# A change to a kernel

A Trainium2 kernel in Tile for eight cores. Each change is traced through the code before it is run; then its result is given, and at the end why.

## The inputs

From the reference program:

~~~python
kernel_name = 'mk_flamingo_gated_d2_seqx_r8_4fc3f5'
~~~

The reference program's inputs, by name, type and shape, before any split over the cores:

~~~text
x: bfloat16 [16, 128, 128]
ctx_1024: bfloat16 [16, 120, 128]
g_xattn: bfloat16 [2]
g_ffn: bfloat16 [2]
L0_xattn_Wq: bfloat16 [128, 128]
L0_xattn_bq: bfloat16 [128]
L0_xattn_Wk: bfloat16 [128, 128]
L0_xattn_bk: bfloat16 [128]
L0_xattn_Wv: bfloat16 [128, 128]
L0_xattn_bv: bfloat16 [128]
L0_xattn_Wo: bfloat16 [128, 128]
L0_xattn_bo: bfloat16 [128]
L0_ffn_norm_scale: bfloat16 [128]
L0_ffn_wg: bfloat16 [128, 16]
L0_ffn_bg: bfloat16 [16]
L0_ffn_w1: bfloat16 [16, 128, 256]
L0_ffn_b1: bfloat16 [16, 256]
L0_ffn_w2: bfloat16 [16, 128, 128]
L0_ffn_b2: bfloat16 [16, 128]
L1_xattn_Wq: bfloat16 [128, 128]
L1_xattn_bq: bfloat16 [128]
L1_xattn_Wk: bfloat16 [128, 128]
L1_xattn_bk: bfloat16 [128]
L1_xattn_Wv: bfloat16 [128, 128]
L1_xattn_bv: bfloat16 [128]
L1_ffn_W_exp: bfloat16 [128, 512]
L1_ffn_b_exp: bfloat16 [512]
L1_ffn_up_weights: bfloat16 [9, 256, 2, 2]
L1_ffn_up_bias: bfloat16 [512]
L1_ffn_down_weights: bfloat16 [9, 256, 2, 2]
L1_ffn_W_con: bfloat16 [512, 128]
L1_ffn_b_con: bfloat16 [128]
L1_ffn_down_bias: bfloat16 [128]
~~~

## The kernel

This version passes the check below.

~~~python
import math
import numpy as np
import ml_dtypes
import concourse.bass as bass
from concourse import mybir
ACTF = mybir.ActivationFunctionType
ALU = mybir.AluOpType
AX = mybir.AxisListType
F32 = mybir.dt.float32
BF16 = mybir.dt.bfloat16
CORES = ("core_a", "core_b", "hbm")
S, M, D, E = 128, 120, 128, 16
EPS = 1e-5
BIG = 3.0e38
def input_shard_spec():
    return {"x": (CORES, None, None), "ctx_1024": (CORES, None, None)}
C_ID = 0
C_MASK = 128
C_EROW = 132
C_N = 136
def _consts():
    c = np.zeros((128, C_N), np.float32)
    p = np.arange(128)
    c[p, C_ID + p] = 1
    for i in range(4):
        c[:, C_MASK + i] = (p % 32) // 8 == i
        c[:, C_EROW + i] = p % 32 == i
    return c.astype(ml_dtypes.bfloat16)
def _sel():
    z = np.zeros((64, 28, 128), np.float32)
    p = np.arange(128)
    for k in range(7):
        lo = 2 ** k
        for c in range(2):
            q = p // lo
            m = q % 2 == c
            z[(q // 2)[m], 2 * k + c, p[m]] = 1
            q = p % (2 * lo)
            m = q // lo == c
            z[(q % lo)[m], 14 + 2 * k + c, p[m]] = 1
    return z.reshape(64, 28 * 128).astype(ml_dtypes.bfloat16)
def kernel(tc, ins, outs):
    nc = tc.nc
    out = outs[0]
    cst = nc.inline_tensor(_consts(), name="ctab")
    csel = nc.inline_tensor(_sel(), name="ctab2")
    kclamp = 1.702 * 7.0 / (1.0 + math.exp(-1.702 * 7.0))
    with (
        tc.manual_schedule(),
        tc.tile_pool(name="w", bufs=1) as w,
        tc.tile_pool(name="a", bufs=1) as a,
        tc.tile_pool(name="ps", bufs=1, space=bass.MemoryType.PSUM) as ps,
    ):
        def prep(shape=(128, 512), dt=F32, tag="prep"):
            return ps.tile(list(shape), dt, name=tag, bufs=2 if tag in ("big0", "big1") else 1)
        def small(b, shape=(128, 512), dt=F32):
            return ps.tile(list(shape), dt, name=f"small{b}", bufs=1)
        def big(b, shape=(128, 512)):
            return ps.tile(list(shape), F32, name=f"big{b}", bufs=2)
        def sb(b, shape, dt, name, bufs=1):
            return a.tile(list(shape), dt, name=f"{name}_{b}", bufs=bufs)
        def tile(name, shape, dt=BF16):
            return w.tile(list(shape), dt, name=name)
        def load(t, src, eng=nc.sync):
            eng.dma_start(out=t, in_=src)
        row = lambda n: ins[n].rearrange("(r d) -> r d", d=128)
        colv = lambda n: ins[n].rearrange("(r p) -> p r", p=128)
        x_in = tile("x_in", [128, 2, 128])
        ct = tile("ct", [128, C_N])
        wk, wq, wv, wo = [tile(n, [128, 128]) for n in ("wk", "wq", "wv", "wo")]
        ctx = tile("ctx", [128, 2, 128])
        cols = tile("cols", [128, 14])
        brow = tile("brow", [1, 3, 128])
        gat = tile("gat", [128, 4])
        wg = tile("wg", [128, 16])
        bg = tile("bg", [128, 16])
        w1 = tile("w1", [128, E, 256])
        w2 = tile("w2", [128, E, 128])
        b2 = tile("b2", [16, 128])
        zs = tile("zs", [64, 28, 128])
        ut = tile("ut", [64, 16 * 127])
        dt_ = tile("dt_", [64, 16 * 127])
        uv = tile("uv", [128, 2, 2, 4])
        dv = tile("dv", [128, 2, 2, 4])
        wexp = tile("wexp", [128, 512])
        wcon = tile("wcon", [128, 4, 128])
        wq1, wk1, wv1 = [tile(n, [128, 128]) for n in ("wq1", "wk1", "wv1")]
        brow2 = tile("brow2", [2, 128])
        upw = ins["L1_ffn_up_weights"].rearrange("k q a b -> k (q a b)")
        dnw = ins["L1_ffn_down_weights"].rearrange("k q a b -> k (q a b)")
        uoff = [16 * (2 ** k - 1) for k in range(7)]
        doff = [sum(2 ** (10 - q) for q in range(k)) for k in range(7)]
        w1d = ins["L0_ffn_w1"].rearrange("e h d -> h e d")
        ones = tile("ones", [128, 128])
        nc.vector.memset(ones[:], 1.0)
        hot = tile("hot", [128, 512])
        nc.gpsimd.memset(hot[:], 1.0)
        def heat(n, cols=512, tag="spare"):
            heater = prep((128, 512), F32, tag)
            for _ in range(n):
                nc.tensor.matmul(heater[:, 0:cols], hot[:, 0:128], hot[:, 0:cols], start=True, stop=True)
        load(x_in[:], ins["x"].rearrange("b s d -> s b d"))
        load(ct[:], cst[:, :])
        load(wk[:], ins["L0_xattn_Wk"][:, :])
        load(ctx[:M], ins["ctx_1024"].rearrange("b s d -> s b d"))
        load(wq[:], ins["L0_xattn_Wq"][:, :])
        load(cols[:, 1:2], colv("L0_xattn_bk"))
        load(cols[:, 0:1], colv("L0_xattn_bq"))
        load(wv[:], ins["L0_xattn_Wv"][:, :])
        load(wo[:], ins["L0_xattn_Wo"][:, :])
        load(wk1[:], ins["L1_xattn_Wk"][:, :])
        load(wq1[:], ins["L1_xattn_Wq"][:, :])
        load(cols[:, 4:5], colv("L1_xattn_bk"))
        load(cols[:, 3:4], colv("L1_xattn_bq"))
        load(gat[:, 0:2], ins["g_xattn"].rearrange("(a e) -> a e", a=1).broadcast_to([128, 2]))
        load(gat[:, 2:4], ins["g_ffn"].rearrange("(a e) -> a e", a=1).broadcast_to([128, 2]))
        load(cols[:, 13:14], colv("L0_xattn_bv"))
        load(brow[:, 1], row("L0_xattn_bo"))
        load(wv1[:], ins["L1_xattn_Wv"][:, :])
        load(brow[:, 2], row("L1_xattn_bv"))
        for t in range(2):
            load(uv[:, t], upw[7 + t].rearrange("(n o f) -> o n f", n=2, f=4))
        for t in range(2):
            load(dv[:, t], dnw[7 + t].rearrange("(n o f) -> o n f", n=2, f=4))
        zsd = csel[:, :].rearrange("p (z q) -> p z q", q=128)
        load(zs[:, 0:14], zsd[:, 0:14])
        def up_load(k, eng):
            f = 4 * 2 ** k
            nn = 2 ** (6 - k)
            load(ut[0:nn, uoff[k]:uoff[k] + 4 * f].rearrange("n (j f) -> n j f", j=4),
                 upw[k].rearrange("(j n f) -> n j f", j=4, f=f), eng)
        for k in range(3):
            up_load(k, nc.sync)
        load(cols[:, 2:3], colv("L0_ffn_norm_scale"))
        b1z = tile("b1z", [128, 256])
        nc.vector.memset(b1z[:], 0.0)
        for c in range(2):
            load(b1z[64 * c:64 * c + 16], ins["L0_ffn_b1"][:, :])
        load(wg[:], ins["L0_ffn_wg"][:, :])
        load(bg[:], ins["L0_ffn_bg"].rearrange("(a e) -> a e", a=1).broadcast_to([128, 16]))
        load(w1[:, 0:4], w1d[:, 0:4])
        load(w1[:, 4:10], w1d[:, 4:10])
        load(w1[:, 10:16], w1d[:, 10:16])
        load(b2[:], ins["L0_ffn_b2"][:, :])
        load(w2[:], ins["L0_ffn_w2"].rearrange("e h d -> h e d"))
        def down_load(k, eng):
            r = 2 ** k
            nn = 2 ** (8 - k)
            load(dt_[0:r, doff[k]:doff[k] + 4 * nn].rearrange("r (n f) -> r n f", n=nn),
                 dnw[k].rearrange("(n r f) -> r n f", n=nn, f=4), eng)
        load(wexp[:], ins["L1_ffn_W_exp"][:, :])
        load(zs[:, 14:28], zsd[:, 14:28])
        for k in range(7):
            down_load(k, nc.sync)
        def late_loads():
            load(cols[:, 9:13], colv("L1_ffn_b_exp"))
            load(wcon[:], ins["L1_ffn_W_con"].rearrange("(j o) d -> o j d", j=4))
        def last_loads():
            load(cols[:, 5:9], colv("L1_ffn_up_bias"))
            load(brow2[0:1], row("L1_ffn_b_con"))
            load(brow2[1:2], row("L1_ffn_down_bias"))
        mhalf = tile("mhalf", [128, 2], F32)
        nc.vector.memset(mhalf[:], -0.5)
        epsv = tile("epsv", [128, 2], F32)
        nc.vector.memset(epsv[:, 0:1], EPS)
        nc.vector.memset(epsv[:, 1:2], EPS * EPS / (1.0 + EPS))
        warm = tile("warm", [128, 4], F32)
        nc.scalar.activation(warm[:, 0:1], mhalf[:, 0:1], ACTF.Exp)
        negm = [tile(f"negm{b}", [128, 4, 32]) for b in range(2)]
        lpad = [tile(f"lpad{b}", [128, 20], F32) for b in range(2)]
        vaug = [tile(f"vaug{b}", [128, E, 9]) for b in range(2)]
        for b in range(2):
            nc.gpsimd.memset(negm[b][:], 0.0)
            nc.gpsimd.memset(vaug[b][:], 1.0)
            nc.gpsimd.memset(lpad[b][:], BIG)
        for k in (6, 5, 4):
            up_load(k, nc.gpsimd)
        def transpose(outp, in_, k=128):
            nc.tensor.transpose(outp, in_, ct[:k, C_ID:C_ID + k])
        def ln_stats(b, xt, tag, n=1):
            st = sb(b, [128, 6], F32, "st" + tag)
            mv = sb(b, [128, 2], F32, "mv" + tag)
            v = sb(b, [128, n], F32, "v" + tag)
            nc.vector.bn_stats(st[:], xt)
            nc.vector.bn_aggr(mv[:], st[:])
            nc.vector.tensor_tensor(v[:], mv[:, 1:2].broadcast_to([128, n]), epsv[:, 0:n], ALU.add)
            return mv, v
        def rpow(b, v, tag, n=1):
            r = sb(b, [128, n], F32, "r" + tag)
            nc.gpsimd.tensor_tensor(r[:], v[:], mhalf[:, 0:n], ALU.pow)
            return r
        def center(b, xt, mv, r, tag):
            xn = sb(b, [128, 128], BF16, "xn" + tag)
            nc.vector.tensor_scalar(xn[:], xt, mv[:, 0:1], r, op0=ALU.subtract, op1=ALU.mult)
            return xn
        def tsmall(b, t):
            p = small(b, (128, 128), BF16)
            transpose(p[:], t[:])
            return p
        x1, base, x2, x3 = [None] * 2, [None] * 2, [None] * 2, [None] * 2
        wT = tile("wT", [128, 4, 128])
        vec = tile("vec", [128, 3], F32)
        ctxT = tile("ctxT", [128, 2, M])
        kbd = [tile(f"kbd{b}", [128, 4, M]) for b in range(2)]
        tg = tile("tg", [128, 4], F32)
        mask = ct[:, C_MASK:C_MASK + 4].unsqueeze(2).broadcast_to([128, 4, M])
        mv, v, r1, xn1, xnT, qT = [None] * 2, [None] * 2, [None] * 2, [None] * 2, [None] * 2, [None] * 2
        for b in range(2):
            mv[b], v[b] = ln_stats(b, x_in[:, b], "1")
            r1[b] = rpow(b, v[b], "1")
        heat(6, 512)
        pw = prep((128, 128), BF16)
        transpose(pw[:], wk[:])
        nc.vector.tensor_copy(wT[:, 0], pw[:])
        for b in range(2):
            xn1[b] = center(b, x_in[:, b], mv[b], r1[b][:], "1")
        pc = prep((128, 2, 128), BF16, "big1")
        for b in range(2):
            nc.tensor.transpose(pc[:, b, 0:M], ctx[:M, b], ct[:M, C_ID:C_ID + M])
        nc.scalar.copy(ctxT[:], pc[:, :, 0:M])
        p = tsmall(0, xn1[0])
        xnT[0] = sb(0, [128, 128], BF16, "xnT")
        nc.scalar.copy(xnT[0][:], p[:])
        pw = prep((128, 128), BF16)
        transpose(pw[:], wq[:])
        nc.scalar.copy(wT[:, 1], pw[:])
        pk = prep((128, 2, M), F32, "big1")
        nc.tensor.matmul(pk[:], wT[:, 0], ctxT[:], start=True, stop=True)
        p = tsmall(1, xn1[1])
        xnT[1] = sb(1, [128, 128], BF16, "xnT")
        nc.scalar.copy(xnT[1][:], p[:])
        nc.vector.tensor_copy(vec[:, 0:2], cols[:, 0:2])
        nc.vector.scalar_tensor_tensor(kbd[0][:], pk[:, 0].unsqueeze(1).broadcast_to([128, 4, M]), vec[:, 1:2], mask,
                                       op0=ALU.add, op1=ALU.mult)
        kT1 = tile("kT1", [128, M])
        nc.scalar.activation(kT1[:], pk[:, 1], ACTF.Identity, bias=vec[:, 1:2])
        up_load(3, nc.gpsimd)
        nc.gpsimd.tensor_tensor(kbd[1][:], kT1[:].unsqueeze(1).broadcast_to([128, 4, M]), mask, ALU.mult)
        def query_mm(b):
            pq = small(b, (128, 128))
            nc.tensor.matmul(pq[:], wT[:, 1], xnT[b][:], start=True, stop=True)
            return pq
        def query(b, pq):
            qT[b] = sb(b, [128, 128], BF16, "qT")
            nc.vector.tensor_scalar(qT[b][:], pq[:], vec[:, 0:1], 8.0 ** -0.5, op0=ALU.add, op1=ALU.mult)
        def max_mm(b, j, tag):
            rr = slice(32 * j, 32 * j + 32)
            s1 = prep((128, 4, M), F32, tag)
            nc.tensor.matmul(s1[:].rearrange("p i k -> p (i k)"), qT[b][rr], kbd[b][rr].rearrange("p i k -> p (i k)"),
                             start=True, stop=True)
            return s1
        def max_red(b, j, s1):
            nc.vector.tensor_reduce(negm[b][:, j, 0:4], s1[:], axis=AX.X, op=ALU.max, negate=True)
        nT, pT = [None] * 2, [None] * 2
        def max_t(b, eng):
            pn = tsmall(b, negm[b][:].rearrange("p j c -> p (j c)").unsqueeze(1)[:, 0])
            nT[b] = sb(b, [128, 128], BF16, "nT")
            (nc.scalar.copy if eng else nc.vector.tensor_copy)(nT[b][:], pn[:])
            pT[b] = sb(b, [128, 4, 4, 128], BF16, "pT")
        def prob_mm(b, js, tags):
            s2 = [prep((128, 512), F32, t) for t in tags]
            for i in range(4):
                for j, s in zip(js, s2):
                    rr = slice(32 * j, 32 * j + 32)
                    o = s[:M, i * 128:i * 128 + 128]
                    nc.tensor.matmul(o, kbd[b][rr, i], qT[b][rr], start=True, stop=False)
                    nc.tensor.matmul(o, ct[rr, C_EROW + i:C_EROW + i + 1].broadcast_to([32, M]), nT[b][rr],
                                     start=False, stop=True)
            return s2
        def prob_exp(b, j, s):
            nc.scalar.activation(pT[b][:M, j].rearrange("p i q -> p (i q)"), s[:M], ACTF.Exp)
        po = [None] * 2
        def pv_mm(b, hs):
            if hs[0] == 0:
                po[b] = small(b, (128, E, 9))
            for h in hs:
                nc.tensor.matmul(po[b][:, h], pT[b][:M, h // 4, h % 4], vaug[b][:M, h], start=True, stop=True)
        obs = [None] * 2
        def attn_o(b):
            rec = sb(b, [128, E], F32, "rec")
            nc.vector.reciprocal(rec[:], po[b][:, :, 8])
            ob = obs[b] = sb(b, [128, E, 8], BF16, "ob")
            nc.vector.tensor_tensor(ob[:], po[b][:, :, 0:8], rec[:].unsqueeze(2).broadcast_to([128, E, 8]), ALU.mult)
        def attn_w(b):
            pot = small(b, (128, 128), BF16)
            transpose(pot[:], obs[b][:].rearrange("p h d -> p (h d)"))
            oT = sb(b, [128, 128], BF16, "oT")
            nc.vector.tensor_copy(oT[:], pot[:])
            px = small(b, (128, 128))
            nc.tensor.matmul(px[:], oT[:], wT[:, 3], start=True, stop=True)
            return px
        def attn_x(b, px):
            x1[b] = tile(f"x1_{b}", [128, 128], F32)
            nc.vector.scalar_tensor_tensor(x1[b][:], px[:], tg[:, 0:1], xr[:, b], op0=ALU.mult, op1=ALU.add)
        ident4 = ct[:, C_ID:C_ID + 128].unsqueeze(1).broadcast_to([128, 4, 128])
        cu = tile("cu", [128, 2, 2, 2, 2])
        cd = tile("cd", [128, 2, 2, 2, 2])
        dgu = tile("dgu", [128, 4, 4, 128])
        dgd = tile("dgd", [128, 4, 4, 128])
        def diag_u(j, eng):
            eng.tensor_tensor(dgu[:, j], ident4,
                              cu[:, j // 2, j % 2].rearrange("p a b -> p (a b)").unsqueeze(2).broadcast_to([128, 4, 128]),
                              ALU.mult)
        def diag_d(i, eng):
            eng.tensor_tensor(dgd[:, i], ident4,
                              cd[:, i // 2, i % 2].rearrange("p a b -> p (a b)").unsqueeze(2).broadcast_to([128, 4, 128]),
                              ALU.mult)
        def coef_up():
            for j1 in range(2):
                for j0 in range(2):
                    nc.gpsimd.tensor_tensor(
                        cu[:, j1, j0],
                        uv[:, 1].rearrange("p i0 (i1 c) -> p c i1 i0", c=2)[:, j1],
                        uv[:, 0].rearrange("p n (i0 c) -> p n c i0", c=2)[:, j1, j0].unsqueeze(1).broadcast_to([128, 2, 2]),
                        ALU.mult)
        fu = [None, None]
        fuo = [8 * (2 ** k - 1) for k in range(7)]
        fus = tile("fus", [128, 1016])
        def sel_up(ks):
            if ks[0] == 0:
                fu[0], fu[1] = bank((128, 504)), bank()
            for k in ks:
                nn, lo = 2 ** (6 - k), 2 ** k
                dst = fu[1][:, 0:512] if k == 6 else fu[0][:, fuo[k]:fuo[k] + 8 * lo]
                src = ut[0:nn, uoff[k]:uoff[k] + 16 * lo].rearrange("n (j r w c) -> n c j w r", j=4, w=2, c=2)
                for c in range(2):
                    nc.tensor.matmul(dst.rearrange("p (j w r) -> p j w r", j=4, w=2), zs[0:nn, 2 * k + c], src[:, c],
                                     start=(c == 0), stop=(c == 1))
        xn2T = [tile(f"xn2T{b}", [128, 128]) for b in range(2)]
        gT = [tile(f"gT{b}", [16, 128]) for b in range(2)]
        gbc = [tile(f"gbc{b}", [128, E, 128]) for b in range(2)]
        mv2, r2 = [None] * 2, [None] * 2
        def moe_const():
            nc.vector.tensor_scalar(vec[:, 2:3], cols[:, 2:3], (1.0 + EPS) ** -0.5, None, op0=ALU.mult)
            b1o = b1z[64:80, 1:256:2]
            nc.vector.tensor_scalar(b1o, b1o, 1.0, None, op0=ALU.add)
        v2s = [None] * 2
        def ln2_ops(b):
            st = sb(b, [128, 6], F32, "st2")
            mv2[b] = sb(b, [128, 2], F32, "mv2")
            v2 = v2s[b] = sb(b, [128, 2], F32, "v2")
            r2[b] = sb(b, [128, 2], F32, "r2")
            nc.vector.bn_stats(st[:], x1[b][:])
            yield
            nc.vector.bn_aggr(mv2[b][:], st[:])
            yield
            nc.vector.tensor_tensor(v2[:], mv2[b][:, 1:2].broadcast_to([128, 2]), epsv[:], ALU.add)
            nc.gpsimd.tensor_tensor(r2[b][:, 1:2], v2[:, 1:2], mhalf[:, 0:1], ALU.pow)
        def ln2_a(b):
            for _ in ln2_ops(b):
                pass
            return v2s[b]
        def ln2_p(b, v2):
            nc.gpsimd.tensor_tensor(r2[b][:, 0:1], v2[:, 0:1], mhalf[:, 0:1], ALU.pow)
        def ln2_b(b):
            xn = center(b, x1[b][:], mv2[b], r2[b][:, 1:2], "2")
            return tsmall(b, xn)
        def ln2_c(b, p, eng):
            if eng:
                nc.scalar.activation(xn2T[b][:], p[:], ACTF.Copy, scale=vec[:, 2:3])
            else:
                nc.vector.tensor_scalar(xn2T[b][:], p[:], vec[:, 2:3], None, op0=ALU.mult)
        nmx, sel, th = [None] * 2, [None] * 2, [None] * 2
        def router_l(b):
            pl = small(b, (128, 16))
            nc.tensor.matmul(pl[:], xn2T[b][:], wg[:], start=True, stop=True)
            return pl
        mx = [None] * 2
        def router_a(b, pl):
            lp = lpad[b]
            nc.vector.tensor_tensor(lp[:, 0:16], pl[:], bg[:], ALU.add)
            yield
            mx[b] = sb(b, [128, 8], F32, "mx")
            nc.vector.max(mx[b][:], lp[:])
            yield
            nmx[b] = sb(b, [128, 1], F32, "nmx")
            nc.vector.tensor_scalar(nmx[b][:], mx[b][:, 4:5], -0.5, None, op0=ALU.mult)
        def router_s(b):
            lp = lpad[b]
            rep = sb(b, [128, 20], F32, "rep")
            nc.vector.match_replace(rep[:], mx[b][:], lp[:], -BIG)
            sel[b] = sb(b, [128, 16], F32, "sel")
            nc.vector.tensor_tensor(sel[b][:], rep[:, 0:16], lp[:, 0:16], ALU.not_equal)
        def router_t(b):
            th[b] = sb(b, [128, 16], F32, "th")
            nc.scalar.activation(th[b][:], lpad[b][:, 0:16], ACTF.Tanh, bias=nmx[b][:], scale=0.5)
        def router_c(b, pg):
            nc.vector.tensor_copy(gT[b][:], pg[:])
            gscr = nc.dram_tensor(f"gscr{b}", [16, 128], BF16)
            nc.sync.dma_start(out=gscr[:, :], in_=gT[b][:])
            nc.sync.dma_start(out=gbc[b][:], in_=gscr[:, :].rearrange("(a e) t -> a e t", a=1).broadcast_to([128, 16, 128]))
        def ffn_base_a(b):
            xf = sb(b, [128, 128], F32, "xf")
            nc.gpsimd.tensor_scalar(xf[:], x1[b][:], mv2[b][:, 0:1], r2[b][:, 0:1], op0=ALU.subtract, op1=ALU.mult)
            return xf
        def ffn_base_b(b, xf):
            base[b] = tile(f"base{b}", [128, 128], F32)
            nc.vector.scalar_tensor_tensor(base[b][:], xf[:], tg[:, 2:3], x1[b][:], op0=ALU.mult, op1=ALU.add)
        py, vs = [None] * 2, [[None] * 4 for _ in range(2)]
        hs, sas, ubs = {}, {}, {}
        cycle = ["big1", "big1", "spare", "prep", "big0", "big0"]
        turn = [0]
        def bank(shape=(128, 512), dt=F32):
            turn[0] += 1
            return prep(shape, dt, cycle[(turn[0] - 1) % 6])
        def h_bias(b, q):
            hs[b, q] = [bank(), bank()]
            for c, h in enumerate(hs[b, q]):
                o = C_ID + 64 * c + 4 * q
                nc.tensor.matmul(h[:], b1z[64 * c:64 * c + 64, c:256:2],
                                 ct[64 * c:64 * c + 64, o:o + 4].unsqueeze(2).broadcast_to([64, 4, 128]),
                                 start=True, stop=False)
        def h_mm(b, q, c):
            for ei in range(4):
                nc.tensor.matmul(hs[b, q][c][:, ei * 128:ei * 128 + 128], w1[:, 4 * q + ei, c:256:2], xn2T[b][:],
                                 start=False, stop=(ei == 3))
        def h_all(b, q):
            h_bias(b, q)
            for c in range(2):
                h_mm(b, q, c)
        def silu(b, q):
            sas[b, q] = sb(b, [128, 512], BF16, "sa", 4)
            nc.scalar.activation(sas[b, q][:], hs[b, q][0][:], ACTF.Silu, scale=1.702)
        def lin(b, q):
            ubs[b, q] = sb(b, [128, 512], BF16, "ub", 4)
            nc.scalar.copy(ubs[b, q][:], hs[b, q][1][:])
        def glu_ops(b, q):
            sc = sb(b, [128, 512], BF16, "sc", 2)
            nc.vector.tensor_scalar(sc[:], sas[b, q][:], kclamp, 1.0 / 1.702, op0=ALU.min, op1=ALU.mult)
            yield
            u = sb(b, [128, 512], BF16, "u", 2)
            nc.vector.tensor_scalar(u[:], ubs[b, q][:], -6.0, 8.0, op0=ALU.max, op1=ALU.min)
            yield
            vs[b][q] = sb(b, [128, 512], BF16, "v", 4)
            nc.vector.tensor_tensor(vs[b][q][:], sc[:], u[:], ALU.mult)
        def glu(b, q):
            for _ in glu_ops(b, q):
                pass
        def moe_y0(b):
            py[b] = small(b, (128, 128))
            nc.tensor.matmul(py[b][:], gT[b][:], b2[:], start=True, stop=False)
        ss = {}
        def moe_s(b, q, eng=nc.vector):
            ss[b, q] = sb(b, [128, 512], BF16, "s", 4)
            eng.tensor_tensor(ss[b, q][:], vs[b][q][:], gbc[b][:, 4 * q:4 * q + 4].rearrange("p e t -> p (e t)"), ALU.mult)
        def moe_y(b, q, last=False):
            for ei in range(4):
                nc.tensor.matmul(py[b][:], ss[b, q][:, ei * 128:ei * 128 + 128], w2[:, 4 * q + ei],
                                 start=False, stop=(last and ei == 3))
        def moe_x(b):
            x2[b] = tile(f"x2_{b}", [128, 128])
            nc.vector.scalar_tensor_tensor(x2[b][:], py[b][:], tg[:, 2:3], base[b][:], op0=ALU.mult, op1=ALU.add)
        gcur = [None]
        def path_up(ks):
            for k in ks:
                lo = 2 ** k
                t = tile(f"g{k}", [128, 4, 2, lo])
                g = fus[:, 0:8].rearrange("p (j l) -> p j l", j=4) if k == 1 else gcur[0]
                nc.gpsimd.tensor_tensor(
                    t[:], fus[:, fuo[k]:fuo[k] + 8 * lo].rearrange("p (j w l) -> p j w l", j=4, w=2),
                    g.unsqueeze(2).broadcast_to([128, 4, 2, lo]), ALU.mult)
                gcur[0] = t[:].rearrange("p j w l -> p j (w l)")
        gbs = [None] * 2
        def router_ops(b):
            dn = sb(b, [128, 16], F32, "dn")
            nc.vector.tensor_scalar(dn[:], th[b][:], -1.0, 1.0, op0=ALU.mult, op1=ALU.add)
            nu = sb(b, [128, 16], F32, "nu")
            nc.vector.scalar_tensor_tensor(nu[:], th[b][:], 1.0, sel[b][:], op0=ALU.add, op1=ALU.mult)
            rd = sb(b, [128, 16], F32, "rd")
            nc.vector.reciprocal(rd[:], dn[:])
            yield
            gs = sb(b, [128, 16], F32, "gs")
            sm = sb(b, [128, 1], F32, "sm")
            nc.vector.scalar_tensor_tensor(gs[:], nu[:], 1.0, rd[:], op0=ALU.mult, op1=ALU.mult, accum_out=sm[:])
            yield
            rs = sb(b, [128, 1], F32, "rs")
            nc.vector.reciprocal(rs[:], sm[:])
            yield
            gbs[b] = sb(b, [128, 16], BF16, "gb")
            nc.vector.tensor_scalar(gbs[b][:], gs[:], rs[:], None, op0=ALU.mult)
        def weave(*gens):
            gens = list(gens)
            while gens:
                for g in list(gens):
                    if next(g, gens) is gens:
                        gens.remove(g)
        def router_b2(b):
            pg = small(b, (16, 128), BF16)
            transpose(pg[:], gbs[b][:])
            return pg
        def h_group(b, q):
            h_all(b, q)
            silu(b, q)
            lin(b, q)
        k1 = tile("k1", [128, 2, M])
        cq = tile("cq", [128, 2, M], F32)
        wqc = tile("wqc", [128, 128])
        wqm = tile("wqm", [128, 1], F32)
        wqj = tile("wqj", [128, 128])
        v1 = tile("v1", [128, 2, 128])
        AT = tile("AT", [128, 128])
        kq = tile("kq", [128, 1], F32)
        kqb = tile("kqb", [128, 1])
        wv1T = tile("wv1T", [128, 128])
        def l1_center():
            nc.scalar.activation(wqj[:], wq1[:], ACTF.Copy, scale=-1.0 / 128, accum_out=wqm[:])
            nc.scalar.activation(wqc[:], wq1[:], ACTF.Identity, bias=wqm[:])
        def l1_kv_a():
            ps_ = small(0, (128, 132))
            pa, pb = ps_[:, 0:128], ps_[:, 128:132]
            nc.tensor.matmul(pa, wk1[:], wqc[:], start=True, stop=True)
            nc.tensor.matmul(pb[:, 0:1], wqc[:], cols[:, 4:5], start=True, stop=True)
            nc.tensor.matmul(pb[:, 1:2], wk1[:], cols[:, 3:4], start=True, stop=True)
            nc.scalar.copy(AT[:], pa)
            nc.scalar.copy(kq[:], pb[:, 0:1])
            nc.scalar.copy(kqb[:], pb[:, 1:2])
        def l1_kv_t():
            pvt = small(1, (128, 128), BF16)
            transpose(pvt[:], wv1[:])
            nc.scalar.copy(wv1T[:], pvt[:])
        def l1_k_mm():
            pk1 = prep((128, 2, 256), F32, "big0")
            nc.tensor.matmul(pk1[:, 0, 0:2 * M], AT[:], ctxT[:].rearrange("p b k -> p (b k)"), start=True, stop=True)
            nc.tensor.matmul(pk1[:, 1, 0:2 * M], kqb[:].broadcast_to([128, 128]),
                             ctxT[:].rearrange("p b k -> p (b k)"), start=True, stop=True)
            nc.scalar.activation(k1[:].rearrange("p b k -> p (b k)"), pk1[:, 0, 0:2 * M], ACTF.Identity, bias=kq[:])
            nc.scalar.copy(cq[:].rearrange("p b k -> p (b k)"), pk1[:, 1, 0:2 * M])
        def l1_v_mm():
            pv1 = prep((128, 2, 128), F32, "big0")
            for b in range(2):
                nc.tensor.matmul(pv1[:M, b], ones[0:1, 0:M], brow[:, 2], start=True, stop=False)
                nc.tensor.matmul(pv1[:M, b], ctxT[:, b], wv1T[:], start=False, stop=True)
            nc.scalar.copy(v1[:M], pv1[:M])
        fds = tile("fds", [128, 1016])
        fdo = [sum(2 ** (9 - q) for q in range(k)) for k in range(7)]
        def sel_down():
            fd = [bank((128, 512)), bank((128, 504))]
            for k in range(7):
                r, nn = 2 ** k, 2 ** (8 - k)
                dst = fd[0][:, 0:512] if k == 0 else fd[1][:, fdo[k] - 512:fdo[k] - 512 + 2 * nn]
                src = dt_[0:r, doff[k]:doff[k] + 4 * nn].rearrange("r (n w c) -> r w n c", w=2, c=2)
                for rw in range(2):
                    nc.tensor.matmul(dst.rearrange("p (n c) -> p n c", c=2), zs[0:r, 14 + 2 * k + rw], src[:, rw],
                                     start=(rw == 0), stop=(rw == 1))
            nc.scalar.copy(fds[:, 0:512], fd[0][:])
            nc.scalar.copy(fds[:, 512:1016], fd[1][:])
        hcur = [fds[:, fdo[6]:fdo[6] + 8]]
        def path_down():
            for k in range(5, -1, -1):
                nn = 2 ** (8 - k)
                t = tile(f"h{k}", [128, nn, 2])
                nc.gpsimd.tensor_tensor(
                    t[:], fds[:, fdo[k]:fdo[k] + 2 * nn].rearrange("p (n c) -> p n c", c=2),
                    hcur[0].unsqueeze(2).broadcast_to([128, nn, 2]), ALU.mult)
                hcur[0] = t[:].rearrange("p n c -> p (n c)")
        def coef_down():
            d7 = dv[:, 0].rearrange("p n (w c) -> p w n c", w=2)
            d8 = dv[:, 1].rearrange("p n (w c) -> p w n c", w=2)
            for i1 in range(2):
                nc.gpsimd.tensor_tensor(cd[:, i1], d7, d8[:, i1].unsqueeze(3).broadcast_to([128, 2, 2, 2]), ALU.mult)
        wup = tile("wup", [128, 4, 128])
        wdn = tile("wdn", [128, 4, 128])
        ubias = tile("ubias", [128, 4])
        wexpT = tile("wexpT", [128, 4, 128])
        PT = tile("PT", [128, 4, 128])
        wc = tile("wc", [128, 4, 128])
        gb_ = tile("gb_", [128, 4], F32)
        def fold_up_t():
            pe = bank((128, 4, 128), BF16)
            for j in range(4):
                transpose(pe[:, j], wexp[:, j * 128:j * 128 + 128])
            nc.scalar.copy(wexpT[:], pe[:])
        def fold_up_a():
            pp_ = bank((128, 4, 128))
            pgb = bank((128, 4))
            for j in range(4):
                nc.tensor.matmul(pp_[:, j], gcur[0][:, j], wexpT[:, j], start=True, stop=True)
                nc.tensor.matmul(pgb[:, j:j + 1], gcur[0][:, j], cols[:, 9 + j:10 + j], start=True, stop=True)
            nc.scalar.copy(PT[:], pp_[:])
            nc.scalar.copy(gb_[:], pgb[:])
        def fold_up_b():
            pwu = bank()
            for j in range(4):
                nc.tensor.matmul(pwu[:], PT[:, j], dgu[:, j].rearrange("p i o -> p (i o)"), start=(j == 0), stop=(j == 3))
            nc.scalar.copy(wup[:].rearrange("p j o -> p (j o)"), pwu[:])
        def fold_up_c():
            tb = tile("tb", [128, 4, 4], F32)
            nc.gpsimd.tensor_tensor(tb[:], cu[:].rearrange("p a b c d -> p (c d) (a b)"),
                                    gb_[:].unsqueeze(1).broadcast_to([128, 4, 4]), ALU.mult)
            t1 = tile("tb1", [128, 4, 2], F32)
            nc.gpsimd.tensor_tensor(t1[:], tb[:, :, 0:2], tb[:, :, 2:4], ALU.add)
            t2 = tile("tb2", [128, 4], F32)
            nc.gpsimd.tensor_tensor(t2[:], t1[:, :, 0], t1[:, :, 1], ALU.add)
            nc.gpsimd.tensor_tensor(ubias[:], t2[:], cols[:, 5:9], ALU.add)
        def fold_down_a():
            pwc = bank((128, 4, 128))
            for j in range(4):
                for i in range(4):
                    nc.tensor.matmul(pwc[:, j], dgd[:, i, j], wcon[:, i], start=(i == 0), stop=(i == 3))
            nc.scalar.copy(wc[:], pwc[:])
        def fold_down_b():
            pwd = bank((128, 4, 128))
            h = hcur[0].rearrange("p (j i) -> p j i", j=4)
            for j in range(4):
                nc.tensor.matmul(pwd[:, j], h[:, j], wc[:, j], start=True, stop=True)
            nc.scalar.copy(wdn[:], pwd[:])
        B2 = range(2)
        st3 = [None] * 2
        psc, pr, ssum = [None] * 2, [None] * 2, [None] * 2
        st4 = [None] * 2
        def l1_scores(b, p):
            xT = sb(b, [128, 128], BF16, "xT3")
            nc.vector.tensor_copy(xT[:], p[:])
            psc[b] = small(b, (128, M))
            nc.tensor.matmul(psc[b][:], xT[:], k1[:, b], start=True, stop=True)
        def l1_stats(b):
            _, v_ = ln_stats(b, x2[b][:], "3")
            st3[b] = rpow(b, v_, "3")
        def l1_probs(b):
            sc = sb(b, [128, M], F32, "scr")
            nc.vector.scalar_tensor_tensor(sc[:], psc[b][:], st3[b][:], cq[:, b], op0=ALU.mult, op1=ALU.add)
            nm = sb(b, [128, 1], F32, "nm")
            nc.vector.tensor_reduce(nm[:], sc[:], axis=AX.X, op=ALU.max, negate=True)
            pr[b] = sb(b, [128, M], BF16, "pr")
            ssum[b] = sb(b, [128, 1], F32, "ssum")
            nc.scalar.activation(pr[b][:], sc[:], ACTF.Exp, bias=nm[:], accum_out=ssum[b][:])
        def l1_out(b):
            pp = small(b, (128, 128), BF16)
            transpose(pp[:M], pr[b][:])
            prT = sb(b, [128, 128], BF16, "prT")
            nc.vector.tensor_copy(prT[:M], pp[:M])
            rs = sb(b, [128, 1], F32, "rs1")
            nc.vector.reciprocal(rs[:], ssum[b][:])
            rg = sb(b, [128, 1], F32, "rg")
            nc.vector.tensor_scalar(rg[:], rs[:], tg[:, 1:2], None, op0=ALU.mult)
            pos = small(b, (128, 128))
            nc.tensor.matmul(pos[:], prT[:M], v1[:M, b], start=True, stop=True)
            return pos, rg
        def l1_x(b, pos, rg):
            x3[b] = tile(f"x3_{b}", [128, 128], F32)
            nc.vector.scalar_tensor_tensor(x3[b][:], pos[:], rg[:], x2[b][:], op0=ALU.mult, op1=ALU.add)
            mv_, v_ = ln_stats(b, x3[b][:], "4")
            st4[b] = mv_, rpow(b, v_, "4")
        every = [tile(f"every{b}", [128, 8, 128]) for b in B2]
        mine = [tile(f"mine{b}", [128, 128]) for b in B2]
        ubT = tile("ubT", [128, 128])
        nc.gpsimd.memset(ubT[:], 0.0)
        ph, gl = [None] * 2, [None] * 2
        def ffn_bias():
            pu = bank((4, 128), BF16)
            transpose(pu[:], ubias[:])
            nc.scalar.copy(ubT[0:4], pu[:])
        def ffn_up0(b):
            ph[b] = bank()
            nc.tensor.matmul(ph[b][:], ubT[:], ct[:, C_ID:C_ID + 4].unsqueeze(2).broadcast_to([128, 4, 128]),
                             start=True, stop=False)
        def ffn_t(b):
            p = tsmall(b, center(b, x3[b][:], st4[b][0], st4[b][1][:], "4"))
            xT = sb(b, [128, 128], BF16, "xT4")
            nc.vector.tensor_copy(xT[:], p[:])
            return xT
        def ffn_up(b, xT):
            for i in range(4):
                nc.tensor.matmul(ph[b][:, i * 128:i * 128 + 128], wup[:, i], xT[:], start=False, stop=(i == 3))
            gl[b] = sb(b, [128, 4, 128], BF16, "gl")
            nc.scalar.activation(gl[b][:].rearrange("p i t -> p (i t)"), ph[b][:], ACTF.Gelu)
        def ffn_down(b):
            pf = small(b, (128, 128))
            nc.tensor.matmul(pf[:], ones[0:2, 0:128], brow2[:], start=True, stop=False)
            for i in range(4):
                nc.tensor.matmul(pf[:], gl[b][:, i], wdn[:, i], start=False, stop=(i == 3))
            nc.vector.scalar_tensor_tensor(mine[b][:], pf[:], tg[:, 3:4], x3[b][:], op0=ALU.mult, op1=ALU.add)
        pq0 = query_mm(0)
        pq1 = query_mm(1)
        query(0, pq0)
        query(1, pq1)
        heat(2)
        s = {}
        for j, t in enumerate(("big0", "big0", "big1", "big1")):
            s[0, j] = max_mm(0, j, t)
        max_red(0, 0, s[0, 0])
        max_red(0, 1, s[0, 1])
        pw = prep((128, 2, 128), BF16)
        transpose(pw[:, 0], wv[:])
        transpose(pw[:, 1], wo[:])
        nc.scalar.copy(wT[:, 2:4], pw[:])
        heat(2, 512, "small1")
        s[1, 0] = max_mm(1, 0, "big0")
        pv = prep((128, 2, 128), F32)
        for b in range(2):
            nc.tensor.matmul(pv[:M, b], ctxT[:, b], wT[:, 2], start=True, stop=True)
        for b in range(2):
            nc.scalar.copy(vaug[b][:M, :, 0:8], pv[:M, b].rearrange("p (h d) -> p h d", d=8))
        max_red(0, 2, s[0, 2])
        s[1, 1] = max_mm(1, 1, "big0")
        nc.scalar.activation(tg[:], gat[:], ACTF.Tanh)
        pb = prep((128, 128), F32, "spare")
        nc.tensor.matmul(pb[:], cols[:, 13:14].broadcast_to([128, 128]), wT[:, 3], start=True, stop=False)
        nc.tensor.matmul(pb[:], ones[0:1, 0:128], brow[:, 1], start=False, stop=True)
        max_red(0, 3, s[0, 3])
        tgo = tile("tgo", [128, 128], F32)
        xr = tile("xr", [128, 2, 128], F32)
        s[1, 2] = max_mm(1, 2, "big1")
        nc.scalar.activation(tgo[:], pb[:], ACTF.Copy, scale=tg[:, 0:1])
        for b in range(2):
            nc.gpsimd.tensor_tensor(xr[:, b], tgo[:], x_in[:, b], ALU.add)
        heat(1, 512, "small1")
        max_red(1, 0, s[1, 0])
        max_t(0, 1)
        l1_center()
        s[1, 3] = max_mm(1, 3, "big1")
        heat(1, 512, "small1")
        e0 = prob_mm(0, (0, 1), ("spare", "prep"))
        max_red(1, 1, s[1, 1])
        e0 += prob_mm(0, (2, 3), ("big0", "big0"))
        for j in range(2):
            prob_exp(0, j, e0[j])
        l1_kv_a()
        heat(1, 512, "small1")
        max_red(1, 2, s[1, 2])
        max_red(1, 3, s[1, 3])
        max_t(1, 0)
        heat(1, 512, "big1")
        e1 = prob_mm(1, (0, 1), ("big1", "big1"))
        for j in range(2, 4):
            prob_exp(0, j, e0[j])
        pv_mm(0, range(0, 8))
        pv_mm(0, range(8, 16))
        e1 += prob_mm(1, (2, 3), ("spare", "prep"))
        for j in range(4):
            prob_exp(1, j, e1[j])
        l1_kv_t()
        l1_k_mm()
        nc.scalar.activation(warm[:, 1:2], mhalf[:, 0:1], ACTF.Silu)
        coef_up()
        for j in range(4):
            diag_u(j, nc.gpsimd)
        coef_down()
        diag_d(0, nc.gpsimd)
        moe_const()
        attn_o(0)
        px0 = attn_w(0)
        heat(1, 512, "big0")
        pv_mm(1, range(16))
        l1_v_mm()
        turn[0] = 0
        h_bias(0, 0)
        attn_x(0, px0)
        v20 = ln2_a(0)
        diag_d(1, nc.gpsimd)
        diag_d(2, nc.gpsimd)
        attn_o(1)
        heat(1, 512, "big0")
        p = ln2_b(0)
        px1 = attn_w(1)
        ln2_c(0, p, 0)
        attn_x(1, px1)
        pl0 = router_l(0)
        for c in range(2):
            h_mm(0, 0, c)
        weave(ln2_ops(1), router_a(0, pl0))
        v21 = v2s[1]
        silu(0, 0)
        router_t(0)
        router_s(0)
        lin(0, 0)
        h_group(0, 1)
        p = ln2_b(1)
        ln2_c(1, p, 1)
        weave(router_ops(0), glu_ops(0, 0))
        h_group(0, 2)
        pl1 = router_l(1)
        pg0 = router_b2(0)
        router_c(0, pg0)
        weave(router_a(1, pl1))
        router_t(1)
        router_s(1)
        glu(0, 1)
        h_group(0, 3)
        weave(router_ops(1), glu_ops(0, 2))
        diag_d(3, nc.gpsimd)
        ln2_p(0, v20)
        xf0 = ffn_base_a(0)
        ln2_p(1, v21)
        xf1 = ffn_base_a(1)
        sel_up(range(7))
        nc.scalar.copy(fus[:, 0:504], fu[0][:])
        nc.scalar.copy(fus[:, 504:1016], fu[1][:])
        path_up(range(1, 7))
        h_group(1, 0)
        h_group(1, 1)
        pg1 = router_b2(1)
        glu(0, 3)
        router_c(1, pg1)
        late_loads()
        glu(1, 0)
        h_group(1, 2)
        glu(1, 1)
        sel_down()
        path_down()
        h_group(1, 3)
        last_loads()
        nc.scalar.activation(warm[:, 2:3], mhalf[:, 0:1], ACTF.Exp)
        ffn_base_b(0, xf0)
        ffn_base_b(1, xf1)
        moe_y0(0)
        for q in range(4):
            moe_s(0, q)
            moe_y(0, q, q == 3)
        glu(1, 2)
        moe_x(0)
        glu(1, 3)
        fold_up_t()
        l1_stats(0)
        p = tsmall(0, x2[0])
        fold_down_a()
        l1_scores(0, p)
        fold_up_a()
        fold_up_c()
        moe_y0(1)
        for q in range(4):
            moe_s(1, q)
            moe_y(1, q, q == 3)
        l1_probs(0)
        moe_x(1)
        fold_up_b()
        o0 = l1_out(0)
        l1_stats(1)
        l1_scores(1, tsmall(1, x2[1]))
        l1_x(0, *o0)
        fold_down_b()
        ffn_bias()
        ffn_up0(0)
        ffn_up0(1)
        l1_probs(1)
        nc.scalar.activation(warm[:, 3:4], mhalf[:, 0:1], ACTF.Gelu)
        xT0 = ffn_t(0)
        o1 = l1_out(1)
        ffn_up(0, xT0)
        l1_x(1, *o1)
        xT1 = ffn_t(1)
        ffn_down(0)
        ffn_up(1, xT1)
        ffn_down(1)
        od = out.rearrange("(r t) (u v) d -> t r u (v d)", t=2, v=8)
        with tc.collective(replica_groups=[list(range(8))], shared_outs=[every[0][:], every[1][:]], sems=2) as cc:
            incs = []
            for b in B2:
                incs.append(cc.remote_dma_broadcast_einops(every[b][:], mine[b][:], remote_sem=cc.sems[b],
                                                           repeat="R (u v) f -> S (R u) v f", sizes={"v": 8}))
            for b in B2:
                cc.wait_inc(cc.sems[b], incs[b], acquire=[every[b][:]])
        for b in B2:
            nc.sync.dma_start(out=od[b], in_=every[b][:].rearrange("p v d -> p (v d)"))
~~~

## The check

Each version is built for the chip and then run in the instruction-level simulator with its race detector on. The run must end, and the outputs must be finite and agree with the reference within bounds. A version can fail by a data race, a semaphore race, a deadlock, NaN or inf, wrong values, a read of memory that it has not written, or a refusal by the build. The simulator fills memory that was never written with NaN and refuses most reads of bytes that still belong to an earlier tile. Tile gives a tile its slot at its first write; tiles of one tag take their slots in the order in which the code first writes them, while other ready work may be reordered; a deadlock over slots is found when the kernel is built. The race detector takes semaphore waits and drains, with what follows from them, as order. Queue order serves between TensorE's matmuls and transposes, except in the row-tile case below; on another engine it does not order a compute instruction's write after an earlier compute instruction's read, whatever the distance. It also counts as data races, when nothing orders them, two engines on one PSUM bank and 32-partition quadrant, reads included; two matmuls from different row tiles of one tiling mode into one bank and quadrant; and two Pool instructions in which different Q7 cores both read or both write the same 16 partitions, the cores being counted from each operand's start partition. A wait on an engine's compute instruction covers its earlier compute instructions. Most reads of SBUF or PSUM bytes last written under another tensor's name are refused, padding included.

## Change 1, to the kernel above

~~~diff
--- before.py
+++ after.py
@@ -152,18 +152,18 @@
         load(zs[:, 14:28], zsd[:, 14:28])
         for k in range(7):
             down_load(k, nc.sync)
-        def late_loads():
-            load(cols[:, 9:13], colv("L1_ffn_b_exp"))
-            load(wcon[:], ins["L1_ffn_W_con"].rearrange("(j o) d -> o j d", j=4))
-        def last_loads():
-            load(cols[:, 5:9], colv("L1_ffn_up_bias"))
-            load(brow2[0:1], row("L1_ffn_b_con"))
-            load(brow2[1:2], row("L1_ffn_down_bias"))
+        load(cols[:, 9:13], colv("L1_ffn_b_exp"))
+        load(wcon[:], ins["L1_ffn_W_con"].rearrange("(j o) d -> o j d", j=4))
+        load(cols[:, 5:9], colv("L1_ffn_up_bias"))
+        load(brow2[0:1], row("L1_ffn_b_con"))
+        load(brow2[1:2], row("L1_ffn_down_bias"))
         mhalf = tile("mhalf", [128, 2], F32)
         nc.vector.memset(mhalf[:], -0.5)
         epsv = tile("epsv", [128, 2], F32)
         nc.vector.memset(epsv[:, 0:1], EPS)
         nc.vector.memset(epsv[:, 1:2], EPS * EPS / (1.0 + EPS))
+        onef = tile("onef", [128, 1], F32)
+        nc.vector.memset(onef[:], 1.0)
         warm = tile("warm", [128, 4], F32)
         nc.scalar.activation(warm[:, 0:1], mhalf[:, 0:1], ACTF.Exp)
         negm = [tile(f"negm{b}", [128, 4, 32]) for b in range(2)]
@@ -281,9 +281,15 @@
             nc.vector.reciprocal(rec[:], po[b][:, :, 8])
             ob = obs[b] = sb(b, [128, E, 8], BF16, "ob")
             nc.vector.tensor_tensor(ob[:], po[b][:, :, 0:8], rec[:].unsqueeze(2).broadcast_to([128, E, 8]), ALU.mult)
-        def attn_w(b):
+        def attn_w(b, fill):
+            pot = attn_w1(b)
+            fill()
+            return attn_w2(b, pot)
+        def attn_w1(b):
             pot = small(b, (128, 128), BF16)
             transpose(pot[:], obs[b][:].rearrange("p h d -> p (h d)"))
+            return pot
+        def attn_w2(b, pot):
             oT = sb(b, [128, 128], BF16, "oT")
             nc.vector.tensor_copy(oT[:], pot[:])
             px = small(b, (128, 128))
@@ -330,8 +336,11 @@
         gT = [tile(f"gT{b}", [16, 128]) for b in range(2)]
         gbc = [tile(f"gbc{b}", [128, E, 128]) for b in range(2)]
         mv2, r2 = [None] * 2, [None] * 2
+        b2s = tile("b2s", [16, 128])
         def moe_const():
             nc.vector.tensor_scalar(vec[:, 2:3], cols[:, 2:3], (1.0 + EPS) ** -0.5, None, op0=ALU.mult)
+            nc.vector.tensor_scalar(tgs[:], tg[:, 2:3], gscale, None, op0=ALU.mult)
+            nc.scalar.activation(b2s[:], b2[:], ACTF.Copy, scale=1.0 / gscale)
             b1o = b1z[64:80, 1:256:2]
             nc.vector.tensor_scalar(b1o, b1o, 1.0, None, op0=ALU.add)
         v2s = [None] * 2
@@ -389,13 +398,14 @@
             gscr = nc.dram_tensor(f"gscr{b}", [16, 128], BF16)
             nc.sync.dma_start(out=gscr[:, :], in_=gT[b][:])
             nc.sync.dma_start(out=gbc[b][:], in_=gscr[:, :].rearrange("(a e) t -> a e t", a=1).broadcast_to([128, 16, 128]))
-        def ffn_base_a(b):
-            xf = sb(b, [128, 128], F32, "xf")
-            nc.gpsimd.tensor_scalar(xf[:], x1[b][:], mv2[b][:, 0:1], r2[b][:, 0:1], op0=ALU.subtract, op1=ALU.mult)
-            return xf
-        def ffn_base_b(b, xf):
+        def ffn_base(b):
+            ln2_p(b, v2s[b])
+            k = sb(b, [128, 3], F32, "bk")
+            nc.gpsimd.tensor_tensor(k[:, 0:1], r2[b][:, 0:1], tg[:, 2:3], ALU.mult)
+            nc.gpsimd.tensor_tensor(k[:, 1:2], k[:, 0:1], onef[:], ALU.add)
+            nc.gpsimd.tensor_tensor(k[:, 2:3], k[:, 0:1], mv2[b][:, 0:1], ALU.mult)
             base[b] = tile(f"base{b}", [128, 128], F32)
-            nc.vector.scalar_tensor_tensor(base[b][:], xf[:], tg[:, 2:3], x1[b][:], op0=ALU.mult, op1=ALU.add)
+            nc.gpsimd.tensor_scalar(base[b][:], x1[b][:], k[:, 1:2], k[:, 2:3], op0=ALU.mult, op1=ALU.subtract)
         py, vs = [None] * 2, [[None] * 4 for _ in range(2)]
         hs, sas, ubs = {}, {}, {}
         cycle = ["big1", "big1", "spare", "prep", "big0", "big0"]
@@ -418,27 +428,27 @@
             h_bias(b, q)
             for c in range(2):
                 h_mm(b, q, c)
+        lscale = kclamp / 8.0
+        gscale = 1.0 / (1.702 * lscale)
+        tgs = tile("tgs", [128, 1], F32)
         def silu(b, q):
-            sas[b, q] = sb(b, [128, 512], BF16, "sa", 4)
-            nc.scalar.activation(sas[b, q][:], hs[b, q][0][:], ACTF.Silu, scale=1.702)
+            sas[b, q] = sb(b, [128, 2, 512], BF16, "sa", 4)
+            nc.scalar.activation(sas[b, q][:, 0], hs[b, q][0][:], ACTF.Silu, scale=1.702)
         def lin(b, q):
-            ubs[b, q] = sb(b, [128, 512], BF16, "ub", 4)
-            nc.scalar.copy(ubs[b, q][:], hs[b, q][1][:])
+            nc.scalar.activation(sas[b, q][:, 1], hs[b, q][1][:], ACTF.Copy, scale=lscale)
         def glu_ops(b, q):
-            sc = sb(b, [128, 512], BF16, "sc", 2)
-            nc.vector.tensor_scalar(sc[:], sas[b, q][:], kclamp, 1.0 / 1.702, op0=ALU.min, op1=ALU.mult)
+            cl = sb(b, [128, 2, 512], BF16, "cl", 2)
+            nc.vector.tensor_scalar(cl[:], sas[b, q][:], -6.0 * lscale, kclamp, op0=ALU.max, op1=ALU.min)
             yield
-            u = sb(b, [128, 512], BF16, "u", 2)
-            nc.vector.tensor_scalar(u[:], ubs[b, q][:], -6.0, 8.0, op0=ALU.max, op1=ALU.min)
             yield
             vs[b][q] = sb(b, [128, 512], BF16, "v", 4)
-            nc.vector.tensor_tensor(vs[b][q][:], sc[:], u[:], ALU.mult)
+            nc.vector.tensor_tensor(vs[b][q][:], cl[:, 0], cl[:, 1], ALU.mult)
         def glu(b, q):
             for _ in glu_ops(b, q):
                 pass
         def moe_y0(b):
             py[b] = small(b, (128, 128))
-            nc.tensor.matmul(py[b][:], gT[b][:], b2[:], start=True, stop=False)
+            nc.tensor.matmul(py[b][:], gT[b][:], b2s[:], start=True, stop=False)
         ss = {}
         def moe_s(b, q, eng=nc.vector):
             ss[b, q] = sb(b, [128, 512], BF16, "s", 4)
@@ -449,7 +459,7 @@
                                  start=False, stop=(last and ei == 3))
         def moe_x(b):
             x2[b] = tile(f"x2_{b}", [128, 128])
-            nc.vector.scalar_tensor_tensor(x2[b][:], py[b][:], tg[:, 2:3], base[b][:], op0=ALU.mult, op1=ALU.add)
+            nc.vector.scalar_tensor_tensor(x2[b][:], py[b][:], tgs[:], base[b][:], op0=ALU.mult, op1=ALU.add)
         gcur = [None]
         def path_up(ks):
             for k in ks:
@@ -545,8 +555,8 @@
             nc.scalar.copy(fds[:, 0:512], fd[0][:])
             nc.scalar.copy(fds[:, 512:1016], fd[1][:])
         hcur = [fds[:, fdo[6]:fdo[6] + 8]]
-        def path_down():
-            for k in range(5, -1, -1):
+        def path_down(ks):
+            for k in ks:
                 nn = 2 ** (8 - k)
                 t = tile(f"h{k}", [128, nn, 2])
                 nc.gpsimd.tensor_tensor(
@@ -565,11 +575,11 @@
         PT = tile("PT", [128, 4, 128])
         wc = tile("wc", [128, 4, 128])
         gb_ = tile("gb_", [128, 4], F32)
-        def fold_up_t():
-            pe = bank((128, 4, 128), BF16)
+        pet = [None]
+        def fold_up_t_mm():
+            pe = pet[0] = bank((128, 4, 128), BF16)
             for j in range(4):
                 transpose(pe[:, j], wexp[:, j * 128:j * 128 + 128])
-            nc.scalar.copy(wexpT[:], pe[:])
         def fold_up_a():
             pp_ = bank((128, 4, 128))
             pgb = bank((128, 4))
@@ -700,16 +710,16 @@
         max_red(0, 3, s[0, 3])
         tgo = tile("tgo", [128, 128], F32)
         xr = tile("xr", [128, 2, 128], F32)
+        heat(1, 512, "small1")
         s[1, 2] = max_mm(1, 2, "big1")
         nc.scalar.activation(tgo[:], pb[:], ACTF.Copy, scale=tg[:, 0:1])
         for b in range(2):
             nc.gpsimd.tensor_tensor(xr[:, b], tgo[:], x_in[:, b], ALU.add)
-        heat(1, 512, "small1")
         max_red(1, 0, s[1, 0])
         max_t(0, 1)
         l1_center()
+        heat(1, 256, "small1")
         s[1, 3] = max_mm(1, 3, "big1")
-        heat(1, 512, "small1")
         e0 = prob_mm(0, (0, 1), ("spare", "prep"))
         max_red(1, 1, s[1, 1])
         e0 += prob_mm(0, (2, 3), ("big0", "big0"))
@@ -739,8 +749,8 @@
         diag_d(0, nc.gpsimd)
         moe_const()
         attn_o(0)
-        px0 = attn_w(0)
-        heat(1, 512, "big0")
+        heat(1, 256, "big0")
+        px0 = attn_w(0, lambda: heat(1, 512, "big0"))
         pv_mm(1, range(16))
         l1_v_mm()
         turn[0] = 0
@@ -750,17 +760,16 @@
         diag_d(1, nc.gpsimd)
         diag_d(2, nc.gpsimd)
         attn_o(1)
-        heat(1, 512, "big0")
         p = ln2_b(0)
-        px1 = attn_w(1)
+        pot1 = attn_w1(1)
         ln2_c(0, p, 0)
+        pl0 = router_l(0)
+        h_mm(0, 0, 0)
+        px1 = attn_w2(1, pot1)
         attn_x(1, px1)
-        pl0 = router_l(0)
-        for c in range(2):
-            h_mm(0, 0, c)
+        silu(0, 0)
+        h_mm(0, 0, 1)
         weave(ln2_ops(1), router_a(0, pl0))
-        v21 = v2s[1]
-        silu(0, 0)
         router_t(0)
         router_s(0)
         lin(0, 0)
@@ -768,78 +777,80 @@
         p = ln2_b(1)
         ln2_c(1, p, 1)
         weave(router_ops(0), glu_ops(0, 0))
-        h_group(0, 2)
+        h_bias(0, 2)
         pl1 = router_l(1)
+        for c in range(2):
+            h_mm(0, 2, c)
+        silu(0, 2)
+        lin(0, 2)
         pg0 = router_b2(0)
-        router_c(0, pg0)
         weave(router_a(1, pl1))
         router_t(1)
+        router_c(0, pg0)
         router_s(1)
-        glu(0, 1)
         h_group(0, 3)
-        weave(router_ops(1), glu_ops(0, 2))
-        diag_d(3, nc.gpsimd)
-        ln2_p(0, v20)
-        xf0 = ffn_base_a(0)
-        ln2_p(1, v21)
-        xf1 = ffn_base_a(1)
+        weave(router_ops(1), glu_ops(0, 1))
+        ffn_base(0)
+        ffn_base(1)
         sel_up(range(7))
+        pg1 = router_b2(1)
         nc.scalar.copy(fus[:, 0:504], fu[0][:])
         nc.scalar.copy(fus[:, 504:1016], fu[1][:])
         path_up(range(1, 7))
+        router_c(1, pg1)
+        glu(0, 2)
         h_group(1, 0)
+        glu(0, 3)
         h_group(1, 1)
-        pg1 = router_b2(1)
-        glu(0, 3)
-        router_c(1, pg1)
-        late_loads()
         glu(1, 0)
         h_group(1, 2)
         glu(1, 1)
         sel_down()
-        path_down()
+        fold_up_t_mm()
+        moe_y0(0)
+        moe_s(0, 2)
+        moe_s(0, 3)
+        for q in range(2):
+            moe_s(0, q, nc.gpsimd)
         h_group(1, 3)
-        last_loads()
+        nc.scalar.copy(wexpT[:], pet[0][:])
+        for q in (2, 3, 0, 1):
+            moe_y(0, q, q == 1)
+        glu(1, 2)
+        path_down((5, 4, 3, 2, 1))
+        fold_up_a()
+        moe_x(0)
+        fold_down_a()
         nc.scalar.activation(warm[:, 2:3], mhalf[:, 0:1], ACTF.Exp)
-        ffn_base_b(0, xf0)
-        ffn_base_b(1, xf1)
-        moe_y0(0)
-        for q in range(4):
-            moe_s(0, q)
-            moe_y(0, q, q == 3)
-        glu(1, 2)
-        moe_x(0)
         glu(1, 3)
-        fold_up_t()
         l1_stats(0)
-        p = tsmall(0, x2[0])
-        fold_down_a()
-        l1_scores(0, p)
-        fold_up_a()
+        path_down((0,))
+        l1_scores(0, tsmall(0, x2[0]))
         fold_up_c()
+        fold_up_b()
         moe_y0(1)
         for q in range(4):
             moe_s(1, q)
             moe_y(1, q, q == 3)
         l1_probs(0)
         moe_x(1)
-        fold_up_b()
+        p = tsmall(1, x2[1])
+        l1_stats(1)
+        l1_scores(1, p)
         o0 = l1_out(0)
-        l1_stats(1)
-        l1_scores(1, tsmall(1, x2[1]))
-        l1_x(0, *o0)
         fold_down_b()
         ffn_bias()
         ffn_up0(0)
         ffn_up0(1)
         l1_probs(1)
         nc.scalar.activation(warm[:, 3:4], mhalf[:, 0:1], ACTF.Gelu)
+        l1_x(0, *o0)
+        o1 = l1_out(1)
+        l1_x(1, *o1)
         xT0 = ffn_t(0)
-        o1 = l1_out(1)
         ffn_up(0, xT0)
-        l1_x(1, *o1)
+        ffn_down(0)
         xT1 = ffn_t(1)
-        ffn_down(0)
         ffn_up(1, xT1)
         ffn_down(1)
         od = out.rearrange("(r t) (u v) d -> t r u (v d)", t=2, v=8)
~~~

### Trace

1. The diff, hunk by hunk.
 - Loads: `late_loads` and `last_loads` become plain loads into `cols`, `wcon`, `brow2`. A new `onef` [128,1] F32 gets a memset of 1.0.
 - `attn_w` splits into `attn_w1` and `attn_w2` with a fill; tags `small0`/`small1`.
 - `moe_const` writes the new `tgs` [128,1] and `b2s` [16,128].
 - `ffn_base_a`/`ffn_base_b` become `ffn_base` on Pool, with `bk` [128,3].
 - `sa` grows to [128,2,512] and absorbs `ub`; `sc` and `u` become `cl`; `moe_y0` reads `b2s`, `moe_x` reads `tgs`.
 - `path_down` takes `ks`; `fold_up_t` becomes `fold_up_t_mm`, and its copy moves to the main sequence.
 - Heaters move or shrink to 256 columns.
 - Main sequence: reordering of attention, router, GLU, MoE, folds and layer 1; `- diag_d(3, nc.gpsimd)` is among the removed lines.

2. Loads. Does `fold_up_a` still get `cols[:, 9:13]`, and `fold_down_a` `wcon`? Both loads now run earlier on the same queue, under the same tile names, and Tile derives the semaphores. `cols[:, 5:9]` and `brow2` are likewise written before `fold_up_c` and `ffn_down`. Closed.

3. New names. `onef` is written by a Vector memset and read in `ffn_base`. `tgs`, `gscale` and `lscale` are defined below `moe_const` but before its call, so the closure finds them. `tg` is written by the Tanh well before `moe_const()`, and `b2` by its load. `b2s` covers all 16 partitions, matching `gT[b]` [16,128] as contraction. Closed.

4. Does the rescaled GLU keep its value? `kclamp` is about 11.914, `lscale` about 1.489, and 8·lscale = kclamp. The single clamp is max(-6·lscale = -8.94), min(kclamp). On the Silu half the lower bound never bites, since Silu stays above -0.28. On the linear half it clamps to [-6, 8] times `lscale`. The product is the old one times 1.702·lscale; `tgs` carries the inverse 1/(1.702·lscale), and `b2s` is divided by `gscale` so that the bias comes out unscaled. Values agree up to rounding.

5. `cl` and `sa` storage. `sa` per slot goes from 1 KiB to 2 KiB while `ub` disappears; `cl` replaces `sc` plus `u`. Net growth is `b2s`, `tgs`, `onef`, `bk` minus `xf`: small. Silu writes `[:, 0]` and the Copy writes `[:, 1]`, so the whole of `sas[b, q]` is written before `cl` reads it. Closed.

6. `ffn_base`: k0 = r·tg, k1 = k0+1, k2 = k0·mean; x1·k1 − k2 = x1 + tg·r·(x1−mean), which is the old base. All operands are SBUF, as the Trainium skill's PSUM page requires for GpSimd. `r2[b][:, 0:1]` is written by `ln2_p(b, v2s[b])` at the top, and `v2s[1]` exists after `weave(ln2_ops(1), ...)`. Closed.

7. Is there a slot cycle on `small0`/`small1`? In order for `small0`: pot0, px0 (read by `attn_x(0)`), p from `ln2_b(0)` (read by `ln2_c`), pl0 (read by `router_a`), pg0 (read by `router_c`), py0 (read by `moe_x(0)`), then x2 transpose, psc0, pp, pos0, and the `ffn_t` and `ffn_down` tiles after `l1_x(0)`. For `small1`: po1, pot1, px1, ln2_b(1), pl1, pg1, py1, x2 transpose, psc1, pp, pos1, and the `ffn_t` and `ffn_down` tiles after `l1_x(1)`. Each reader precedes the next first write in code. The moved `pl0` waits on `ln2_c(0, p, 0)`, already issued. No cycle.

8. Bank turns, reset to 0: h(0,0) big1×2; h(0,1) spare, prep; h(0,2) big0×2; h(0,3) big1×2; sel_up spare, prep; h(1,0) big0×2; h(1,1) big1×2; h(1,2) spare, prep; sel_down big0×2; pet, turn 19, big1; h(1,3), turns 20 and 21, big1 and spare. The copy from `pet` is issued only after `h_group(1, 3)`. Does turn 20 need the slot of `pet`? big1 has two slots and the earlier occupants from h(1,1) were already read, so no. fold_up_a takes prep and big0, fold_down_a big0, fold_up_b and fold_down_b big1. No cycle.

9. `path_down((5, 4, 3, 2, 1))` then `path_down((0,))` leave `hcur[0]` at h0 before `fold_down_b`. `path_up` is complete before `fold_up_a`, and `wexpT` is copied before it. Closed.

10. The removed `diag_d(3, nc.gpsimd)`: who now writes `dgd[:, 3]`? `dgd` is [128,4,4,128], and its only writer is `eng.tensor_tensor(dgd[:, i], ident4, ...)` in `diag_d`. The remaining calls are `diag_d(0, ...)` beside `coef_down()`, and `diag_d(1, ...)` and `diag_d(2, ...)` after `ln2_a(0)`, all context lines. No added line contains `diag_d(3`. Hunk offsets are consistent (old 739 to new 749, old 750 to new 760, old 768 to new 777), so nothing unprinted is inserted between hunks.

11. Who reads it? `fold_down_a()` remains, now after `moe_x(0)`: `nc.tensor.matmul(pwc[:, j], dgd[:, i, j], wcon[:, i], start=(i == 0), stop=(i == 3))`. With j = 0: i = 0, 1, 2 read written blocks; i = 3 reads `dgd[:, 3, 0]`, 128×128 bf16 at element offset 3·512 of the row, never written. The same holds for j = 1, 2, 3. `dgd` is in the bufs=1 pool `w`, with no memset. The read is of never-written bytes on every schedule; the consequence would be NaN in `wc`, `wdn`, and the output, but the read comes first.

12. Remaining places. `moe_s(0, q, nc.gpsimd)` reads SBUF only. `moe_y` runs in order 2, 3, 0, 1 with stop at q = 1, and py0 starts with `start=True`. `ffn_bias` and `ffn_up0` are unchanged. The collective is unchanged. Nothing there precedes the finding.

13. Weighing: slots, scaling and ordering close. The certain fault is the fourth diagonal block, left without a writer and still consumed by the contraction for i = 3. The forecast is a refused read of unwritten memory at `fold_down_a`, with NaN as the less likely label for the same cause.

Verdict before the run: it reads memory that it has not written, or goes out of bounds (chance of passing: 3 in 100).

### Result

The version read memory that it had not written, or went out of bounds.

~~~text
concourse.bass_interp.WorkerFailure: Worker process crashed during simulation: 1 (exit code 1), 2 (exit code 1), 3 (exit code 1), 4 (exit code 1), 5 (exit code 1), 6 (exit code 1), 7 (exit code 1), 8 (exit code 1)
Worker 1 raised RuntimeError: Attempt to read data for sbuf tensor dgd_274 (id: 67) accessed memory that's uninitialized
(The other workers' errors are in this exception's `raised`, and on stderr.)
~~~

## Trying a fix

Steps 10 and 11 found this fault: the `dgd_274` of the message is the tile `dgd`, whose block `dgd[:, 3]` lost its only writer. The worker numbers 1 to 8 show all eight processes crashing. The missing diagonal must be produced before `fold_down_a()`; its former Pool position suffices.

~~~diff
--- before.py
+++ after.py
@@ -791,4 +791,5 @@
         h_group(0, 3)
         weave(router_ops(1), glu_ops(0, 1))
+        diag_d(3, nc.gpsimd)
         ffn_base(0)
         ffn_base(1)
~~~

The four calls of `diag_d` now fill all four blocks of `dgd`, and `coef_down()` has written `cd` before them. The added Pool instruction takes no slot and no new space, and reads and writes SBUF from partition 0 only. The remaining risk is a later fault that the refused read hid, such as a value outside the bounds through the rescaled gated unit with `b2s` in bf16. That risk looks small. Chance of passing: 90 in 100.

The patched version passed the check.

The run confirms that the missing diagonal was the fault and that no further fault was hidden in the simulator's check; the patched version was not run on a chip. The patch cures the fault and takes back only the removal of that one call. The forecast's "from partition 0 only" holds of the start: the instruction covers 128 partitions. By the code, another place would be beside `diag_d(2, nc.gpsimd)`, since `coef_down()` comes earlier; no run tested it.

## Why change 1 failed

The deciding rule is in the check's text: a version can fail by a read of memory that it has not written. Tile can order a read behind a write that the code contains, but it supplies no missing write. Before the change, the fourth `diag_d` call stood ahead of `fold_down_a()` and wrote `dgd[:, 3]`. A chip would be harmed too: by the code, the fourth term of every `pwc[:, j]` would use whatever bytes lie there (not run).

The trace in hindsight. The forecast was right, and for the right cause. Step 10 decided it, by listing the remaining `diag_d` calls after the removed one; step 11 followed the gap to the i = 3 matmul, and its offset 3·512 = 1536 recounts correctly. Step 5 is wrong to speak of a net growth: the two `xf` tiles gave up 2·512 bytes in each partition, and `b2s`, `tgs`, `onef` and `bk` take less than half of that. Its conclusion that space is no problem stands.

The patched version differs from the failing one by one line, so the slot, rescaling and new-name doubts of steps 2 to 9 and 12 are settled as far as the simulator's check goes. The NaN in `wc`, `wdn` and the output that step 11 mentions was not seen in a run, since the read was refused first.

To carry over. When a change reorders a long call sequence, list every removed call that fills one block of a larger tile, and check that each block the consumer's loop reads still has a writer before it.
